# A change to a kernel

A Trainium2 kernel in raw Bass. Each change is traced through the code before it is run; then its result is given, and at the end why.

## The inputs

The reference program's inputs, by name, type and shape:

~~~text
L0_attn_x: float32 [1, 2048, 512]
L0_attn_w_qkv: float32 [512, 1536]
L0_attn_w_out: float32 [512, 512]
L0_attn_q_gain: float32 [16]
L0_ffn_gate_w: float32 [512, 8]
L0_ffn_w_gate: float32 [8, 512, 352]
L0_ffn_w_up: float32 [8, 512, 352]
L0_ffn_w_down: float32 [8, 352, 512]
L0_ffn_sw_gate: float32 [512, 704]
L0_ffn_sw_up: float32 [512, 704]
L0_ffn_sw_down: float32 [704, 512]
~~~

## The kernel

This version passes the check below. Parts that the changes do not touch are left out, as marked.

~~~python
from contextlib import ExitStack
import numpy as np
import concourse.bass as bass
import concourse.mybir as mybir
F32 = mybir.dt.float32
F32R = mybir.dt.float32r
BF16 = mybir.dt.bfloat16
I32 = mybir.dt.int32
U32 = mybir.dt.uint32
ALU = mybir.AluOpType
ACT = mybir.ActivationFunctionType
AX = mybir.AxisListType.X
P = 128
T, D = 2048, 512
NT, KC = T // P, D // P
HEADS, HD = 16, 32
HG = 4
NG = HEADS // HG
CH = 512
NC, TPC = T // CH, CH // P
E, TOPK, FH, FS = 8, 2, 352, 704
MAX_TILES = TOPK * T // P + E - 1
# ... lines 23 to 26 left out
STEP_AT = [0, 4, 12, 24, 40]
# ... lines 28 to 61 left out
def direct_of(g):
    return DIRECT_LAST if isinstance(g, int) and g == NG - 1 else DIRECT
# ... lines 64 to 66 left out
    at, at_first = table
# ... lines 68 to 88 left out
def build(nc, x, x_across, w_qkv, w_out, q_gain, gate_w, w_gate, w_up, w_down, sw_gate, sw_up, sw_down,
          rope_cos, rope_sin, numbers, out):
    with ExitStack() as ctx:
# ... lines 92 to 95 left out
        def at(name, offset, shape, dt):
            size = int(np.prod(shape[1:])) * (2 if dt == BF16 else 4)
            assert BASE + offset + size <= TOP, (name, offset, size)
            return nc.alloc_sbuf_tensor_at(name, shape, dt, offset=BASE + offset)
# ... lines 100 to 109 left out
        qk_even = at("qk_even", 176128, [P, 2, TPC, HG, HD], F32)
        qk_odd = at("qk_odd", 192512, [P, 2, TPC, HG, HD], F32)
        qk = [qk_even, qk_odd]
        squares = at("squares", 180224, [P, 2, TPC, HG, HD], F32)
        squares_third = at("squares_third", 69632, [P, 2, TPC, HG, HD], F32)
        squares_second = at("squares_second", 196608, [P, 2, TPC, HG, HD], F32)
        rope_prod = at("rope_prod", 207360, [P, 2, 2, TPC, HG // 2, HD // 2], F32)
        wqkv_raw = at("wqkv_raw", 129024, [P, KC, 3 * P], F32)
        turned_h = at("turned_h", 184320, [P, 2, CH], F32R)
        turned_l = at("turned_l", 188416, [P, 2, CH], F32R)
        y_norm = at("y_norm", 196608, [P, 2, CH], F32)
        inv_sum = at("inv_sum", 200704, [P, CH], F32)
        cos = at("cos", 202752, [P, NC, TPC, HD // 2], F32)
        sin = at("sin", 204800, [P, NC, TPC, HD // 2], F32)
        ident = at("ident", 209408, [P, P], F32)
        ident_b = at("ident_b", 206848, [P, P], BF16)
        mask_b = at("mask_b", 207104, [P, P], BF16)
        ones = at("ones", 209920, [P, HD], F32)
        gain = at("gain", 210048, [P, HEADS], F32)
        gain_abs = at("gain_abs", 210112, [P, HEADS], F32)
        shift = at("shift", 210176, [P, HEADS // 2], F32)
        sq_sum = at("sq_sum", 210208, [P, 2, TPC, HG], F32)
        inv_norm = at("inv_norm", 210464, [P, 2, TPC, HG], F32)
        newton = at("newton", 210592, [P, 2, TPC, HG], F32)
        shift_now = at("shift_now", 212128, [P, 2], F32)
        inv_col = at("inv_col", 210720, [P, CH // 32], F32)
        scores = ctx.enter_context(nc.psum_tensor("scores", [P, 2, 2, CH], F32))
        bank = [ctx.enter_context(nc.psum_tensor(f"bank{n}", [P, CH], F32)) for n in range(4)]
        y_ps, sums_ps, qkv_ps, turn_ps = bank
        y_dram = nc.dram_tensor("y_scratch", [NG, P, T], F32, kind="Internal").ap()
        turn_dram = nc.dram_tensor("turn_scratch", [NC, 2, 2, P, CH], F32, kind="Internal").ap()
        consts_ready, mask_filled = sem("consts_ready"), sem("mask_filled")
        tables_loaded = sem("tables_loaded")
        shift_steps, shift_copied = sem("shift_steps"), sem("shift_copied")
        x_loaded = [sem(f"x_loaded{n}") for n in range(len(X_UNITS))]
        xT_high, xT_low = sem("xT_high"), sem("xT_low")
        w_loaded, w_high, w_low = sem("w_loaded"), sem("w_high"), sem("w_low")
        qkv_done, qkv_copied = sem("qkv_done"), sem("qkv_copied")
        norm_steps, inv_normed, sums_inverted = sem("norm_steps"), sem("inv_normed"), sem("sums_inverted")
        normed = sem("normed")
        q_products, k_products, q_roped, k_roped = sem("q_products"), sem("k_products"), sem("q_roped"), sem("k_roped")
        turned, turn_high, turn_low = sem("turned"), sem("turn_high"), sem("turn_low")
        turn_stored = [sem(f"turn_stored{n}") for n in range(2)]
        q_stacked, k_stacked = sem("q_stacked"), sem("k_stacked")
        scores_ready, exp_done, pv_done = sem("scores_ready"), sem("exp_done"), sem("pv_done")
        masked, triangle_made = sem("masked"), sem("triangle_made")
        sum_dve, sum_pool = sem("sum_dve"), sem("sum_pool")
        sums_done, sums_read = sem("sums_done"), sem("sums_read")
        y_copied, y_ready = sem("y_copied"), sem("y_ready")
        y_stored = [sem(f"y_stored{n}") for n in range(2)]
        x1T_h = at("x1T_h", 0, [P, KC, T], F32R)
        x1T_l = at("x1T_l", 32768, [P, KC, T], F32R)
        x1 = at("x1", 65536, [P, NT, D], F32)
        x_res = at("x_res", 193536, [P, 4, D], F32)
        rows = at("rows", 106496, [P, 4, D], F32)
        y_raw = at("y_raw", 114688, [P, 4, NG, P], F32)
        wo_l = at("wo_l", 122880, [P, NG, D], F32R)
        gw_raw = at("gw_raw", 131072, [P, KC, E], F32)
        gw_split = at("gw_split", 131200, [P, KC, 2 * E], F32R)
        part = at("part", 201728, [2 * E, 2, CH], F32)
        wo_raw = at("wo_raw", 176128, [P, NG, D], F32)
        wo_h = at("wo_h", 185344, [P, NG, D], F32R)
        y_h = at("y_h", 98304, [P, 2, NG, P], F32R)
        y_l = at("y_l", 102400, [P, 2, NG, P], F32R)
        y_first = [at(f"y_first{n}", 8192 * (n // 2) + 4096 + 2048 * (n % 2), [P, NG, P], F32) for n in range(TPC)]
        x_first = [at(f"x_first{n}", 16384 + 8192 * (n // 2) + 4096 + 2048 * (n % 2), [P, D], F32) for n in range(TPC)]
        GATE, UP, DOWN = 0, 2 * KC * FH, 4 * KC * FH
        SLOT = 4 * KC * FH + 6 * D
        FIRST_H, SECOND_H = 2 * P + P // 2, 3 * P
        MIXED = P // 2
# ... lines 180 to 185 stand in the diff
        hid_h = at("hid_h", 189440, [P, 3, CH], F32R)
        hid_l = at("hid_l", 195584, [P, 3, CH], F32R)
        stage = at("stage", 201728, [P, 2, D], F32)
        R0 = 179200
        logits = at("logits", R0, [P, NT, E], F32)
        shares = at("shares", R0 + 512, [P, NT, E], F32)
        top_values = at("top_values", R0 + 1024, [P, NT, E], F32)
        top_index = at("top_index", R0 + 1536, [P, NT, E], U32)
        ended = at("ended", R0, [P, MAX_TILES, E - 1], F32)
        chosen = at("chosen", R0 + 2048, [P, TOPK, NT, E], F32)
        place = at("place", R0 + 3072, [P, NT, E], F32)
        earlier_b = at("earlier_b", R0 + 3584, [P, NT + 1, E], BF16)
        same_b = at("same_b", R0 + 3872, [P, E], BF16)
        scan = at("scan", R0 + 3904, [P, 4, E + 4], F32)
        placed = at("placed", R0 + 4096, [P, TOPK, NT, E], F32)
        totals_b = at("totals_b", R0 + 5888, [P, P], BF16)
        product = at("product", R0 + 5120, [P, NT, E], F32)
        chosen_b = at("chosen_b", R0 + 5632, [P, NT, E], BF16)
        row_max = at("row_max", 205824, [P, NT], F32)
        row_sum = at("row_sum", 205888, [P, NT], F32)
        top_float = at("top_float", 205952, [P, NT, TOPK], F32)
        place_float = at("place_float", 206080, [P, TOPK, NT], F32)
        tiles_int = at("tiles_int", 206208, [P, E], I32)
        tiles_of = at("tiles_of", 206240, [P, E], F32)
        tile_start = at("tile_start", 206336, [P, E], F32)
        tile_expert = at("tile_expert", 206368, [P, MAX_TILES], F32)
        weight = at("weight", 206528, [P, TOPK, NT], F32)
        x_tile = [at("x_tile0", 201728, [P, D], F32), at("x_tile1", 199424, [P, D], F32)]
        x_second = at("x_second", 203776, [P, D], F32)
        xt_h = at("xt_h", 185344, [P, KC, P], F32R)
        xt_l = at("xt_l", 187392, [P, KC, P], F32R)
        xt_second_h = at("xt_second_h", 189440, [P, KC, P], F32R)
        xt_second_l = at("xt_second_l", 191488, [P, KC, P], F32R)
        silu_t = at("silu_t", 193536, [P, FH], F32)
        hidden = at("hidden", 194944, [P, FH], F32)
        ht_h = at("ht_h", 196352, [P, 3, P], F32R)
        ht_l = at("ht_l", 197888, [P, 3, P], F32R)
        y_tile = at("y_tile", 189440, [P, 2, D], F32)
        extra = at("extra", 133120, [P, 4, TOPK, D], F32)
        stats = at("stats", 207360, [P, TPC, 6], F32)
        moments = at("moments", 207456, [P, TPC, 2], F32)
        var_eps = at("var_eps", 207488, [P, TPC], F32)
        rstd = at("rstd", 207616, [P, 2, TPC], F32)
        mean_over = at("mean_over", 207648, [P, 2, TPC], F32)
        ln_work = at("ln_work", 207552, [P, TPC], F32)
        minus_half = at("minus_half", 207680, [P, 1], F32)
        last_var = at("last_var", 207712, [P, TPC], F32)
        last_rstd = at("last_rstd", 207744, [P, TPC], F32)
        last_over = at("last_over", 207776, [P, TPC], F32)
        place_int = at("place_int", 210784, [P, TOPK, NT], I32)
        tile_slot = at("tile_slot", 210912, [P, MAX_TILES], I32)
        tile_needs = at("tile_needs", 211072, [P, MAX_TILES], I32)
        tile_numbers = at("tile_numbers", 211392, [P, MAX_TILES], F32)
        tri_b = at("tri_b", 211584, [P, P], BF16)
        ones_b = at("ones_b", 211840, [P, P], BF16)
        start_int = at("start_int", 212096, [P, E], I32)
        zeros = at("zeros", 212160, [P, P], F32)
        HC = [(0, P), (P, P), (2 * P, FH - 2 * P)]
        xs_dram = nc.dram_tensor("x_sorted", [MAX_TILES * P, D], F32, kind="Internal").ap()
        ys_dram = nc.dram_tensor("y_sorted", [MAX_TILES * P, D], F32, kind="Internal").ap()
        half_dram = nc.dram_tensor("first_half", [T, D], F32, kind="Internal").ap()
        lot0_high, lot0_low, ln_ready = sem("lot0_high"), sem("lot0_low"), sem("ln_ready")
        wo_loaded, wo_high, wo_low = sem("wo_loaded"), sem("wo_high"), sem("wo_low")
        y_loaded = [sem(f"y_loaded{n}") for n in range(4)]
        x_row_loaded = [sem(f"x_row_loaded{n}") for n in range(8)]
        y_high, y_low = sem("y_high"), sem("y_low")
        projected, res_added, ln_steps, x1_ready = sem("projected"), sem("res_added"), sem("ln_steps"), sem("x1_ready")
        x1_turned, x1T_high, x1T_low = sem("x1_turned"), sem("x1T_high"), sem("x1T_low")
        part_done, part_copied = sem("part_done"), sem("part_copied")
        logits_done, router_steps, router_exp, tables_made = sem("logits_done"), sem("router_steps"), sem("router_exp"), sem("tables_made")
        earlier_made, totalled, counted = sem("earlier_made"), sem("totalled"), sem("counted")
        ffn_loaded = [sem(f"ffn_loaded{n}") for n in range(3)]
        ffn_high, ffn_low = sem("ffn_high"), sem("ffn_low")
# ... lines 259 to 266 left out
        xs_turned, xt_high, xt_low = sem("xs_turned"), sem("xt_high"), sem("xt_low")
        tile_gated, tile_upped, tile_silu, tile_hidden = sem("tile_gated"), sem("tile_upped"), sem("tile_silu"), sem("tile_hidden")
# ... lines 269 to 288 left out
        gate_tile, up_tile, xt_ps, ht_ps, out_tile = scores[:, 0, 0], scores[:, 0, 1], scores[:, 1, 0], scores[:, 1, 1], bank[0]
        LOTS = E + 2
        PIECES = 3
        RAW_AT = [0, KC * FH, 2 * KC * FH]
        def slot_of(lot):
            return (lot + 1) % 2
        def weights_of(lot):
            if 0 < lot < LOTS - 1:
# ... lines 297 to 299 left out
        def raw_at(lot, piece):
            return (0, SECOND_H * KC, RAW_AT[2])[piece] if lot == LOTS - 1 else RAW_AT[piece]
        def areas_of(lot, piece):
            slot, start = slot_of(lot), raw_at(lot, piece)
            if lot == 0 and piece < 2:
                rows_ = raw[:, start:start + KC * FIRST_H].rearrange("p (k n) -> p k n", k=KC)
                full = [ffn_w[:, slot, f:f + 2 * KC * P].rearrange("p (k n) -> p k n", k=KC)
                        for f in ((GATE_0, UP_0)[piece] + low * 2 * KC * P for low in range(2))]
                mixed = [ffn_w[:, slot, f:f + KC * P].rearrange("p (k n) -> p k n", k=KC)[:, :, MIXED * piece:MIXED * (piece + 1)]
                         for f in (MIX_0 + low * KC * P for low in range(2))]
                return [(rows_[:, :, 0:2 * P], full), (rows_[:, :, 2 * P:FIRST_H], mixed)]
            if lot == 0:
                return [(raw[p0:p1, start + a:start + b], [ffn_w[p0:p1, slot, DOWN_0 + low * 3 * D + a:DOWN_0 + low * 3 * D + b] for low in range(2)])
                        for p0, p1, a, b in ((0, P, 0, 2 * D), (MIXED, P, 2 * D, 3 * D))]
            if lot == LOTS - 1 and piece < 2:
                n, first = KC * SECOND_H, (GATE_1, UP_1)[piece]
                return [(raw[:, start:start + n], [ffn_w[:, slot, first + low * n:first + (low + 1) * n] for low in range(2)])]
            if lot == LOTS - 1:
                return [(raw[:, start:start + 2 * D], [ffn_w[:, slot, DOWN_1 + low * 3 * D:DOWN_1 + low * 3 * D + 2 * D] for low in range(2)]),
                        (raw[:, start + 2 * D:start + 3 * D], [ffn_w[:, slot, DOWN_1 + 2 * D:DOWN_1 + 3 * D], spill[:]])]
            first = (GATE, UP, DOWN)[piece]
            n = KC * FH if piece < 2 else 3 * D
            r, full = FH - 2 * P, 2 * D
# ... lines 323 to 326 left out
            return [(raw[0:p, start + a:start + b],
                     [ffn_w[0:p, slot, first + low * n + a:first + low * n + b] for low in range(2)]) for p, a, b in cuts]
        def shared_chunks(half):
            return [(0, P), (0, P), (MIXED, P)] if half == 0 else [(0, P)] * 3
        def stationary(half, slot, which, low, k, hc):
            if half == 0 and hc == 2:
                first = MIX_0 + (low * KC + k) * P
            elif half == 0:
                first = (GATE_0, UP_0)[which] + (low * KC + k) * 2 * P + hc * P
            else:
                first = (GATE_1, UP_1)[which] + (low * KC + k) * SECOND_H + hc * P
            return ffn_w[:, slot, first:first + P]
        def shared_down(half, slot, low, hc):
            p0, p1 = shared_chunks(half)[hc]
            if half == 1 and (low, hc) == (1, 2):
                return spill[:]
            first = (DOWN_0, DOWN_1)[half] + (low * 3 + hc) * D
            return ffn_w[p0:p1, slot, first:first + D]
# ... lines 345 to 348 left out
        def load_piece(sp, lot, piece):
            if lot == 1:
                sp.wait_ge(lot0_low, piece + 1)
            if 1 < lot < LOTS - 1:
                sp.wait_ge(ffn_low, PIECES * (lot - 2) + piece + 1)
            if lot == LOTS - 1:
                sp.wait_ge(ffn_low, PIECES * (lot - 2) + (2, 3, 5)[piece])
# ... lines 356 to 359 left out
            else:
                sp.dma_start(to[:, 0:2 * D].rearrange("p (k n) -> p k n", k=2), src[0:2 * P].rearrange("(k p) n -> p k n", p=P)).then_inc(ffn_loaded[piece], 16)
                p0 = MIXED if lot == 0 else 0
                sp.dma_start(to[p0:p0 + src.shape[0] - 2 * P, 2 * D:3 * D], src[2 * P:]).then_inc(ffn_loaded[piece], 16)
        def tail_sync(sp):
            for n in range(2):
                sp.wait_ge(y_stored[n], 16 * NC * NG // 2)
            sp.wait_ge(y_ready, NC * NG)
            for t in range(TPC, 2 * TPC):
                load_x_row(sp, t)
            for t in range(2 * TPC, NT):
                if t >= TPC + 8:
                    sp.wait_ge(x1_ready, t - 7)
                load_x_row(sp, t)
                if t == 2 * TPC:
                    sp.wait_ge(sums_done, len(ADDING) * NG)
                    sp.wait_ge(wo_low, NG + 1)
                    for piece in range(PIECES):
                        load_piece(sp, 0, piece)
                sp.wait_ge(y_low, t - 3)
                sp.wait_ge(y_high, t - 3)
                load_y(sp, t)
            for piece in range(2):
                load_piece(sp, 1, piece)
            def store_half(t):
                sp.wait_ge(down_read, t + 1)
                sp.dma_start(half_dram[t * P:(t + 1) * P, :], stage[:, t % 2]).then_inc(half_stored[t % 2], 16)
            for t in range(TPC):
                store_half(t)
            for t in range(TPC, 2 * TPC):
                store_half(t)
            sp.wait_ge(router_steps, R_STEPS)
            load_piece(sp, 1, 2)
            wait_scattered(sp, SCATTER_ORDER[-1])
            for piece in range(PIECES):
                load_piece(sp, 2, piece)
            for n in range(2):
                sp.wait_ge(half_stored[n], 16 * STASHED // 2)
            sp.wait_ge(xs_first_loaded[1], 16 * KC)
            for c in range(STASHED // TPC):
                wait_scattered(sp, c)
                for t in range(TPC * c, TPC * (c + 1)):
                    sp.dma_start(x1[:, t], half_dram[t * P:(t + 1) * P, :]).then_inc(half_loaded, 16)
            for lot in range(3, LOTS):
                for piece in range(PIECES):
                    load_piece(sp, lot, piece)
            for t in list(range(NT - TPC)) + [NT - 2, NT - TPC, NT - 1]:
                if t <= NT - TPC:
                    sp.wait_ge(out_ready, t + 1)
                else:
                    sp.wait_ge(last_ready, t + 3 - NT)
                sp.dma_start(out_rows[t * P:(t + 1) * P, :], x1[:, t]).then_inc(out_stored, 16)
            sp.wait_ge(out_stored, 16 * NT)
        def tail_tensor(pe):
            pe.wait_ge(wo_high, NG + 1)
            pe.wait_ge(wo_low, NG + 1)
            for t in range(NT):
                pe.wait_ge(y_high, t + 1)
                pe.wait_ge(y_low, t + 1)
                if t >= 4:
                    pe.wait_ge(res_added, t - 3)
                for m, (ys, ws) in enumerate(((y_h, wo_h), (y_l, wo_h), (y_h, wo_l))):
                    for g in range(NG):
                        mm = nc.tensor.matmul(z_ps[t % 4], ys[:, t % 2, g, :], ws[:, g, :],
                                              start=(m == 0 and g == 0), stop=(m == 2 and g == NG - 1))
                mm.then_inc(projected, 1)
                if t >= TURN_LAG:
                    pe_turn_x1(pe, t - TURN_LAG)
                if t in PARTS_AT:
                    pe_parts(pe, PARTS_AT.index(t))
                if t - 1 in PARTS_AT:
                    pe_logits(pe, PARTS_AT.index(t - 1))
            for s in range(NT - TURN_LAG, NT - TPC):
                pe_turn_x1(pe, s)
# ... lines 434 to 440 stand in the diff
                step(engine, j, (j + 1) // 2, j % 2)
            pairs = (MAX_TILES - 7) // 2
            with engine.Fori(0, pairs) as pair:
                for odd in range(2):
                    step(engine, 2 * pair + (3 + odd), pair + 2, 1 - odd)
            for j in range(3 + 2 * pairs, MAX_TILES + 1):
                step(engine, j, (j + 1) // 2, j % 2)
        def is_tile(j):
            return not isinstance(j, int) or j < MAX_TILES
        def has_last(j):
# ... lines 451 to 499 stand in the diff
            return (xt_second_h, xt_second_l) if isinstance(i, int) and i == 1 else (xt_h, xt_l)
        def tile_product(to, slot, first, j):
            high, low_part = xt_of(j)
            for m, (xs, low) in enumerate(((high, 0), (low_part, 0), (high, 1))):
                for k in range(KC):
                    mm = nc.tensor.matmul(to[:, 0:FH], xs[:, k, :], moving(slot, first + (low * KC + k) * FH, FH),
                                          start=(m == 0 and k == 0), stop=(m == 2 and k == KC - 1))
            return mm
        def pe_turn_x1(pe, s):
            pe.wait_ge(x1_ready, s + 1)
            if s >= 2:
                pe.wait_ge(x1T_low, s - 1)
            for k in range(KC):
                mm = nc.tensor.transpose(x1T_ps[s % 2][:, k * P:(k + 1) * P], x1[:, s, k * P:(k + 1) * P], ident[:])
            mm.then_inc(x1_turned, 1)
        def pe_parts(pe, c):
            pe.wait_ge(x1T_high, TPC * (c + 1))
            pe.wait_ge(x1T_low, TPC * (c + 1))
            if c:
                pe.wait_ge(part_copied, c)
            for m, xs in enumerate((x1T_h, x1T_l)):
                for k in range(KC):
                    mm = nc.tensor.matmul(part_ps[0:2 * E, :], gw_split[:, k, :], xs[:, k, c * CH:(c + 1) * CH],
                                          start=(m == 0 and k == 0), stop=(m == 1 and k == KC - 1))
            mm.then_inc(part_done, 1)
        def pe_logits(pe, c):
            pe.wait_ge(part_copied, c + 1)
            for tt in range(TPC):
                t = TPC * c + tt
                mm = nc.tensor.transpose(logits_ps[:, 2 * E * t:2 * E * (t + 1)], part[:, c % 2, tt * P:(tt + 1) * P], ident[0:2 * E, 0:2 * E])
            mm.then_inc(logits_done, 1)
        def act_copy_parts(act, c):
            act.wait_ge(part_done, c + 1)
            if c >= 2:
# ... lines 534 to 540 stand in the diff
            if half == 0:
                pe.wait_ge(lot0_low, PIECES)
            for c in range(NC + 1):
                for hc, (p0, p1) in enumerate(shared_chunks(half)):
                    b = half * NC + c
                    if c < NC:
                        n = b * 3 + hc
                        if n >= 2:
                            pe.wait_ge(product_done, n - 1)
                        for which in range(1 if p0 else 2):
                            if half == 1 and c == 0 and hc == 0:
                                pe.wait_ge(ffn_low, PIECES * (lot - 1) + which + 1)
                            for m, (xs, low) in enumerate(((x1T_h, 0), (x1T_l, 0), (x1T_h, 1))):
                                for k in range(KC):
                                    mm = nc.tensor.matmul(scores[:, which, n % 2, :], stationary(half, slot, which, low, k, hc),
                                                          xs[:, k, c * CH:(c + 1) * CH],
                                                          start=(m == 0 and k == 0), stop=(m == 2 and k == KC - 1))
                            mm.then_inc(gated, 2 if p0 else 1)
                            if half == 0 and n == 2 and which == 0:
                                pe_parts(pe, 3)
                            if half == 1 and c == 0 and hc == 0 and which == 0:
                                pe_tile_down(pe, MAX_TILES)
                        if half == 0 and n == 0:
                            pe_parts(pe, 2)
                        if half == 0 and n < 2:
                            for s in range(NT - TPC + 2 * n, NT - TPC + 2 * n + 2):
                                pe_turn_x1(pe, s)
                        if half == 0 and 1 <= n < 3:
                            pe_logits(pe, n + 1)
                    if half == 1 and hc == 0 and c == 1:
                        pe.wait_ge(tile_copied, MAX_TILES)
                        pe.wait_ge(ffn_low, PIECES * lot)
                    if hc == 0 and 0 < c < NC:
                        for tt in range(TPC):
                            pe_shared_down(pe, half, slot, c - 1, tt, range(3))
                            if half == 0 and NC * (c - 1) + tt == TOTALS_AFTER:
                                pe_totals(pe)
                            if half == 0 and NC * (c - 1) + tt == COUNT_AFTER:
                                pe_count(pe)
                    if hc == 0 and c == NC:
                        for tt in range(2):
                            pe_shared_down(pe, half, slot, c - 1, tt, range(2))
                        for tt in range(2):
                            pe_shared_down(pe, half, slot, c - 1, tt, range(2, 3))
                        for tt in range(2, TPC):
                            pe_shared_down(pe, half, slot, c - 1, tt, range(3))
        def pe_shared_down(pe, half, slot, c, tt, parts):
            b = half * NC + c
            n = NC * b + tt
            if parts[0] == 0 and n >= 2:
                pe.wait_ge(down_read, n - 1)
            pe.wait_ge(hid_high, 3 * b + parts[-1] + 1)
            pe.wait_ge(hid_low, 3 * b + parts[-1] + 1)
            for k in parts:
                k0, k1 = shared_chunks(half)[k]
                for m, (hs, low) in enumerate(((hid_h, 0), (hid_l, 0), (hid_h, 1))):
                    mm = nc.tensor.matmul(bank[n % 2][:], hs[k0:k1, k, tt * P:(tt + 1) * P], shared_down(half, slot, low, k),
                                          start=(m == 0 and k == 0), stop=(m == 2 and k == 2))
            if parts[-1] == 2:
                mm.then_inc(down_done, 1)
        def pe_totals(pe):
            pe.wait_ge(router_steps, CHOSEN_STEPS)
            pe.wait_ge(tables_made, 1)
            nc.tensor.matmul(counts_ps[:, TOTALS:TOTALS + P], chosen_b[:].rearrange("p t e -> p (t e)"), ones_b[:],
                             start=True, stop=True).then_inc(totalled, 1)
        def pe_count(pe):
            pe.wait_ge(router_steps, TOTAL_STEPS)
            pe.wait_ge(earlier_made, 1)
            nc.tensor.matmul(counts_ps[:, 0:(NT + 1) * E], totals_b[:], earlier_b[:].rearrange("p t e -> p (t e)"), start=True, stop=False)
            nc.tensor.matmul(counts_ps[:, 0:NT * E], tri_b[:], chosen_b[:].rearrange("p t e -> p (t e)"), start=False, stop=True).then_inc(counted, 1)
# ... lines 611 to 617 left out
        def tail_scalar(act):
            for t in range(NT + 2):
# ... lines 620 to 624 left out
                if t in LOT0_HIGH_AT:
# ... lines 626 to 629 left out
                    for src, (high, low) in areas_of(0, piece):
# ... lines 631 to 638 left out
            each_tile(act, act_tile)
# ... lines 640 to 646 left out
        def load_x_tile(engine, to, first_row, landed):
            for q in range(KC):
                engine.dma_start(to[HD * q:HD * (q + 1)].rearrange("b (r n) -> b r n", r=KC),
                                 xs_dram[bass.ds(first_row, P), P * q:P * (q + 1)].rearrange("(r b) n -> b r n", b=HD)).then_inc(landed, 16)
        def act_split_x(act, i, odd):
            act.wait_ge(xs_turned, i + 1)
            if not isinstance(i, int) or i > 1:
                act.wait_ge(tile_upped, i)
            elif i:
# ... lines 656 to 658 left out
            nc.scalar.copy(by_token(xt_of(i)[0][:]), by_block(xt_ps)).then_inc(xt_high, 1)
            if not isinstance(i, int) or i + 2 < MAX_TILES:
                load_x_tile(act, x_tile[odd], (i + 2) * P, xs_loaded[odd])
        def act_tile(act, j, half, odd):
            if is_tile(j):
                act.wait_ge(tile_gated, j + 1)
                if has_last(j):
                    act.wait_ge(tile_hidden, j)
                nc.scalar.activation(silu_t[:], gate_tile[:, 0:FH], ACT.Silu).then_inc(tile_silu, 1)
            if has_last(j):
                act.wait_ge(hid_turned, j)
                if not isinstance(j, int) or j > 1:
                    act.wait_ge(tile_done, j)
                nc.scalar.copy(ht_h[:, 0:2], ht_ps[:, 0:2 * P].rearrange("p (k n) -> p k n", k=2))
                nc.scalar.copy(ht_h[0:FH - 2 * P, 2], ht_ps[0:FH - 2 * P, 2 * P:3 * P]).then_inc(ht_high, 1)
            if has_next(j):
                act_split_x(act, j + 1, 1 - odd)
            if has_last(j):
                act.wait_ge(tile_done, j + 1)
                if not isinstance(j, int) or j > 2:
                    act.wait_ge(ys_stored[1 - odd], 16 * half - 16)
                nc.scalar.copy(y_tile[:, 1 - odd], out_tile[:]).then_inc(tile_copied, 1)
                act.wait_ge(tile_copied, j)
                act.dma_start(ys_dram[bass.ds((j - 1) * P, P), :], y_tile[:, 1 - odd]).then_inc(ys_stored[1 - odd], 16)
# ... lines 683 to 690 left out
        def act_shared(act, half):
            for c in range(NC):
                b = half * NC + c
                for hc, (p0, p1) in enumerate(shared_chunks(half)):
# ... lines 695 to 698 left out
                    if half == 1 and n == 3 * NC:
                        act.wait_ge(ht_low, MAX_TILES)
                        for i in range(2):
                            act.wait_ge(ys_stored[i], 16 * ((MAX_TILES + 1 - i) // 2))
# ... lines 703 to 719 left out
                    if half == 0 and n == ROUTER_AT[0]:
                        act.wait_ge(router_steps, 6)
# ... lines 722 to 756 left out
        def tail_vector(dve):
            for t in range(NT + 2):
# ... lines 759 to 772 left out
                if t in LOT0_LOW_AT:
                    piece = LOT0_LOW_AT.index(t)
                    dve.wait_ge(lot0_high, piece + 1)
                    for src, (high, low) in areas_of(0, piece):
                        last = nc.vector.tensor_tensor(low, src, high.bitcast(F32), ALU.subtract)
                    last.then_inc(lot0_low, 1)
            dve_shared(dve, 0)
            each_tile(dve, dve_tile)
            dve_shared(dve, 1)
            first = slice(0, TPC - 1)
            dve.wait_ge(last_powered, 1)
            nc.vector.scalar_tensor_tensor(last_over[:, first], moments[:, first, 0], -1.0, last_rstd[:, first], ALU.mult, ALU.mult).then_inc(last_steps, 1)
# ... lines 785 to 820 left out
        def dve_turn_x(dve, i, half, odd):
            second = isinstance(i, int) and i == 1
            if isinstance(i, int) and i < 2:
                dve.wait_ge(xs_first_loaded[i], 16 * KC)
            else:
                dve.wait_ge(xs_loaded[odd], 16 * KC * half)
            if not isinstance(i, int) or i:
                dve.wait_ge(xt_low, i)
            else:
                dve.wait_ge(product_done, 3 * NC)
            nc.vector.transpose(xt_ps, (x_second if second else x_tile[odd])[:]).then_inc(xs_turned, 1)
        def dve_split_x(dve, i):
            dve.wait_ge(xt_high, i + 1)
            high, low = xt_of(i)
            nc.vector.tensor_tensor(by_token(low[:]), by_block(xt_ps), by_token(high[:].bitcast(F32)),
                                    ALU.subtract).then_inc(xt_low, 1)
        def dve_tile(dve, j, half, odd):
            if has_last(j):
# ... lines 839 to 841 left out
                nc.vector.tensor_tensor(ht_l[0:FH - 2 * P, 2], ht_ps[0:FH - 2 * P, 2 * P:3 * P],
                                        ht_h[0:FH - 2 * P, 2].bitcast(F32), ALU.subtract).then_inc(ht_low, 1)
            first = isinstance(j, int) and j == 0
            if has_next(j):
                dve_turn_x(dve, j + 1, half, 1 - odd)
            if first:
                dve_split_x(dve, 1)
            if is_tile(j):
                dve.wait_ge(tile_silu, j + 1)
                dve.wait_ge(tile_upped, j + 1)
                if has_last(j):
                    dve.wait_ge(hid_turned, j)
                nc.vector.tensor_tensor(hidden[:], silu_t[:], up_tile[:, 0:FH], ALU.mult).then_inc(tile_hidden, 1)
            if has_next(j) and not first:
# ... lines 856 to 952 left out
        R_STEPS = 40
        step = [0]
        def done(inst):
            inst.then_inc(router_steps, 1)
            step[0] += 1
            nc.vector.wait_ge(router_steps, step[0])
        def router(dve, part):
# ... lines 960 to 973 left out
            elif part == 1:
# ... lines 975 to 984 left out
            elif part == 2:
# ... lines 986 to 999 left out
            elif part == 3:
# ... lines 1001 to 1005 left out
            elif part == 4:
# ... lines 1007 to 1010 left out
            elif part == 5:
                done(ve.tensor_scalar(tile_start[:], scan[:, 3, 3:E + 3], 1.0, None, ALU.add))
                done(ve.tensor_copy(start_int[:], tile_start[:]))
                shape = [P, MAX_TILES, E - 1]
# ... lines 1015 to 1017 left out
            else:
                done(ve.tensor_copy(tile_slot[:], tile_expert[:]))
                done(ve.tensor_scalar(tile_slot[:], tile_slot[:], 1, None, ALU.bitwise_and))
                done(ve.tensor_scalar(tile_expert[:], tile_expert[:], 1.0, float(PIECES), ALU.add, ALU.mult))
                done(ve.tensor_copy(tile_needs[:], tile_expert[:]))
                assert step[0] == R_STEPS, step[0]
        def split_piece(pool, lot, piece):
            m = PIECES * (lot - 1) + piece
            pool.wait_ge(ffn_loaded[piece], (16 if piece < 2 else 32) * (lot + 1))
            if lot == LOTS - 1 and piece == 2:
                pool.wait_ge(half_stored[1], 16 * STASHED // 2)
            areas = areas_of(lot, piece)
            for src, (high, low) in areas:
# ... lines 1031 to 1034 left out
            for src, (high, low) in areas:
                last = nc.gpsimd.tensor_tensor(low, src, high.bitcast(F32), ALU.subtract)
            last.then_inc(ffn_low, 1)
        def pool_split_wo(pool, piece):
# ... lines 1039 to 1042 left out
            if piece < NG:
                raw_part, high, low = wo_raw[:, piece], wo_h[:, piece], wo_l[:, piece]
                one = ones[:, 0:1].broadcast_to([P, D])
            else:
                raw_part, high, low = gw_raw[:], gw_split[:, :, 0:E], gw_split[:, :, E:2 * E]
# ... lines 1048 to 1050 left out
            nc.gpsimd.tensor_tensor(low, raw_part, high.bitcast(F32), ALU.subtract).then_inc(wo_low, 1)
        def tail_gpsimd(pool):
# ... lines 1053 to 1059 left out
            pool.wait_ge(router_steps, 4)
            nc.gpsimd.affine_select(out=earlier_b[:], in_=same_b[:].unsqueeze(1).broadcast_to([P, NT + 1, E]), compare_op=ALU.is_gt, fill=0.0,
                                    base=0, pattern=[[E, NT + 1], [0, E]], channel_multiplier=-1).then_inc(earlier_made, 1)
            pool.wait_ge(router_steps, CHOSEN_STEPS)
            for piece in range(2):
                split_piece(pool, 1, piece)
            pool.wait_ge(router_steps, PLACE_STEPS)
            pool.wait_ge(zero_filled, 16 * MAX_TILES)
            sent = 0
            for c in SCATTER_ORDER:
                for t in range(TPC * c, TPC * (c + 1)):
                    for k in range(TOPK):
# ... lines 1072 to 1074 left out
                        nc.gpsimd.indirect_dma_start(out=xs_dram, out_offset=bass.IndirectOffsetOnAxis(ap=place_int[:, k, t:t + 1], axis=0),
# ... lines 1076 to 1083 left out
            pool.wait_ge(router_steps, R_STEPS)
            pool.wait_ge(down_done, NT)
            for lot in range(2, LOTS):
                if lot >= 3:
                    pool.wait_ge(tile_done, pool.value_load(start_int[0:1, lot - 2:lot - 1], min_val=1, max_val=MAX_TILES + 1))
                for piece in range(PIECES):
                    split_piece(pool, lot, piece)
            pool.wait_ge(tile_done, MAX_TILES + 1)
            for i in range(2):
                pool.wait_ge(ys_stored[i], 16 * ((MAX_TILES + 1 - i) // 2))
            for t in range(NT):
# ... lines 1095 to 1099 left out
                for k in range(TOPK):
                    nc.gpsimd.indirect_dma_start(out=extra[:, t % 4, k], out_offset=None, in_=ys_dram,
                                                 in_offset=bass.IndirectOffsetOnAxis(ap=place_int[:, k, t:t + 1], axis=0)).then_inc(gathered[t % 4], 16)
# ... lines 1103 to 1107 left out
        def later(g):
            return not isinstance(g, int) or g > 0
        def sums_before(g, i):
            return len(ADDING) * g + ADDING.index(i)
        def has_following(g):
            return not isinstance(g, int) or g + 1 < NG
# ... lines 1114 to 1130 left out
        def _(sp):
# ... lines 1132 to 1140 left out
            sp.dma_start(tile_numbers[:], numbers.rearrange("(a h) -> a h", a=1).broadcast_to([P, MAX_TILES])).then_inc(numbers_loaded, 16)
            def fill_zeros(part):
# ... lines 1143 to 1145 left out
                sp.dma_start(rows.rearrange("r d -> (r d)").rearrange("(p m n) -> p m n", p=P, n=P),
                             zeros[:].unsqueeze(1).broadcast_to([P, D // P, P])).then_inc(zero_filled, 16)
# ... lines 1148 to 1212 left out
        def pe_project(g, c, tt):
# ... lines 1214 to 1218 left out
            elif n >= 3:
# ... lines 1220 to 1224 left out
            for m, (xs, ws) in enumerate(((xT_h, wqkv_h), (xT_l, wqkv_h), (xT_h, wqkv_l))):
                if tt == 0 and c == 0 and m == 2:
                    nc.tensor.wait_ge(w_low, g + 1)
                for k in range(KC):
                    mm = nc.tensor.matmul(qkv_bank(n)[:, 0:3 * P], xs[:, k, tok], ws[:, k, :],
                                          start=(m == 0 and k == 0), stop=(m == 2 and k == KC - 1))
            mm.then_inc(qkv_done, 1)
        def pe_turn(g, c, which):
# ... lines 1233 to 1239 left out
            for tt in range(TPC):
                mm = nc.tensor.transpose(turn_ps[:, tt * P:(tt + 1) * P],
                                         qk[c % 2][:, which, tt].rearrange("p h d -> p (h d)"), ident[:])
            mm.then_inc(turned, 1)
        def pe_scores(g, slot):
# ... lines 1245 to 1251 left out
            for p in range(2):
                if later(g) or slot:
                    nc.tensor.wait_ge(exp_done, 2 * n + p - 1)
                elif p == 0:
# ... lines 1256 to 1258 left out
                for hh in range(2):
                    h = 2 * p + hh
                    by_product = slot in MASK_BY_PRODUCT
                    mm = nc.tensor.matmul(scores[:, p, hh, lo:CH], k_stack[0:3 * HD, h, j * P:(j + 1) * P],
                                          q_stack[0:3 * HD, i % 2, h, lo:CH], start=True, stop=not by_product)
                    if by_product:
                        mm = nc.tensor.matmul(scores[:, p, hh, lo:lo + P], ident_b[:], mask_b[:],
                                              start=False, stop=True)
                mm.then_inc(scores_ready, 1)
# ... lines 1268 to 1284 left out
        def pe_values(g, slot):
# ... lines 1286 to 1294 left out
            if slot in direct_of(g):
                first = min(direct_of(g) & set(range(STEP_AT[i], STEP_AT[i + 1]))) == slot
                if first and (later(g) or i):
                    nc.tensor.wait_ge(sums_read, step)
                for h in range(HG):
                    nc.tensor.matmul(sums_ps[HD * h:HD * (h + 1), lo:CH], ones[:], exponents(g, slot)[:, h, lo:CH],
                                     start=first, stop=(slot == last))
            for h in range(HG):
                mm = nc.tensor.matmul(y_ps[HD * h:HD * (h + 1), lo:CH],
                                      v_sb[:, j, HD * h:HD * (h + 1)], exponents(g, slot)[:, h, lo:CH],
                                      start=(slot == STEP_AT[i]), stop=(slot == last))
            mm.then_inc(pv_done, 1)
        def pe_sums(g, i):
            nc.tensor.wait_ge(sum_dve, added(g, STEP_AT[i + 1] - 1))
            for h in range(HG):
                mm = nc.tensor.matmul(sums_ps[HD * h:HD * (h + 1), :], ones[:], key_sum[:, h, :],
                                      start=False, stop=(STEP_AT[i + 1] - 1 not in direct_of(g)))
            mm.then_inc(sums_done, 1)
# ... lines 1313 to 1360 left out
        def act_copy_y(g, i):
# ... lines 1362 to 1365 left out
            elif i == 0:
# ... lines 1367 to 1385 left out
        def _(act):
            for kind, n in OPENING_HIGH:
                if kind == "x":
                    act_x_high(n)
                elif kind == "p":
# ... lines 1391 to 1393 left out
            def group(g):
# ... lines 1395 to 1398 left out
                nc.scalar.copy(shift_now[:], shift[:, bass.ds(2 * g, 2)]).then_inc(shift_copied, 1)
# ... lines 1400 to 1445 left out
        def dve_norms(g, c, inside=None):
# ... lines 1447 to 1455 left out
            nc.vector.tensor_tensor(inv_norm[:, 0], inv_norm[:, 0],
                                    gain[:, bass.ds(HG * g, HG)].unsqueeze(1).broadcast_to([P, TPC, HG]),
# ... lines 1458 to 1465 left out
        def rotate(engine, which, C, c, products, done):
            half, shape = HD // 2, [P, TPC, HG // 2, HD // 2]
            even, prod = qk[c % 2][:, which, :, 0::2, :], rope_prod[:, which]
            first, second = even[:, :, :, 0:half], even[:, :, :, half:HD]
# ... lines 1470 to 1472 left out
            engine.tensor_tensor(prod[:, 1], first, sn, ALU.mult)
            engine.tensor_tensor(first, first, cs, ALU.mult)
            engine.tensor_tensor(second, second, cs, ALU.mult).then_inc(products, 1)
            engine.wait_ge(products, C + 1)
            engine.tensor_tensor(first, first, prod[:, 0], ALU.subtract).then_inc(done, 1)
# ... lines 1478 to 1523 left out
        def _(dve):
            for kind, n in OPENING_LOW:
                if kind == "x":
                    dve_x_low(n)
                elif kind == "w":
                    dve_split_w(0)
                    dve_first_w_low()
                elif kind == "shift":
                    dve_shift(dve)
                elif kind == "norm":
                    dve_norms(0, n)
                elif kind == "rotate":
# ... lines 1536 to 1596 left out
def kernel(L0_attn_x, L0_attn_w_qkv, L0_attn_w_out, L0_attn_q_gain, L0_ffn_gate_w, L0_ffn_w_gate, L0_ffn_w_up,
# ... lines 1598 to 1600 left out
    half = HD // 2
# ... lines 1602 to 1605 left out
    def by_quarter(w):
        return w.reshape(E, KC, KC, HD, FH).transpose(0, 2, 1, 3, 4).reshape(E, D, FH)
    def by_row(table):
        return table.reshape(NT, P, half).transpose(1, 0, 2).reshape(P, NT * half)
    arrays = dict(x=L0_attn_x, x_across=x_across, w_qkv=w_grouped, w_out=L0_attn_w_out, q_gain=L0_attn_q_gain,
                  gate_w=L0_ffn_gate_w, w_gate=by_quarter(L0_ffn_w_gate), w_up=by_quarter(L0_ffn_w_up), w_down=L0_ffn_w_down,
                  sw_gate=L0_ffn_sw_gate, sw_up=L0_ffn_sw_up, sw_down=L0_ffn_sw_down,
                  rope_cos=by_row(np.cos(theta)), rope_sin=by_row(np.sin(theta)), numbers=np.arange(MAX_TILES, dtype=np.float32))
# ... lines 1614 to 1621 left out
~~~

## The check

Each version is built for the chip and then run in the instruction-level simulator with its race detector on. The run must end, and the outputs must be finite and agree with the reference within bounds. A version can fail by a data race, a semaphore race, a deadlock, NaN or inf, wrong values, a read of memory that it has not written, or a refusal by the build. The simulator fills memory that was never written with NaN and refuses most reads of bytes that still belong to an earlier tile. The race detector takes semaphore waits and drains, with what follows from them, as order. Queue order serves between TensorE's matmuls and transposes, except in the row-tile case below; on another engine it does not order a compute instruction's write after an earlier compute instruction's read, whatever the distance. It also counts as data races, when nothing orders them, two engines on one PSUM bank and 32-partition quadrant, reads included; two matmuls from different row tiles of one tiling mode into one bank and quadrant; and two Pool instructions in which different Q7 cores both read or both write the same 16 partitions, the cores being counted from each operand's start partition. A wait on an engine's compute instruction covers its earlier compute instructions. Most reads of SBUF or PSUM bytes last written under another tensor's name are refused, padding included.

## Change 1, to the kernel above

~~~diff
--- before.py
+++ after.py
@@ -180,6 +180,8 @@
         GATE_0, UP_0, MIX_0, DOWN_0 = 0, 4 * KC * P, 8 * KC * P, 10 * KC * P
         GATE_1, UP_1, DOWN_1 = 0, 2 * KC * SECOND_H, 4 * KC * SECOND_H
         ffn_w = at("ffn_w", 98304, [P, 2, SLOT], F32R)
+        weights_from = {first: at(f"weights_from{first}", 98304 + 4 * first, [P, 2, SLOT], F32R)
+                        for first in [GATE + n * FH for n in range(4 * KC)] + [DOWN + n * D for n in range(6)]}
         spill = at("spill", 203776, [P, D], F32R)
         raw = at("raw", 167936, [P, SLOT // 2], F32)
         silu = at("silu", 185344, [P, 2, CH], F32)
@@ -434,7 +436,8 @@
             pe_shared(pe, 0)
             pe.wait_ge(product_done, 3 * NC)
             pe.sem_inc(tile_done, 1)
-            each_tile(pe, pe_tile)
+            for j in range(MAX_TILES + 1):
+                pe_tile(pe, j)
             pe_shared(pe, 1)
         def each_tile(engine, step):
             for j in range(3):
@@ -451,49 +454,43 @@
             return not isinstance(j, int) or j > 0
         def has_next(j):
             return not isinstance(j, int) or j + 1 < MAX_TILES
-        def pe_tile(pe, j, half, odd):
-            if isinstance(j, int) and j == 0:
-                slot = slot_of(1)
+        slots = [slot_of(1)]
+        def pe_tile(pe, j):
+            if 0 < j < MAX_TILES:
+                if j == 1:
+                    pe.wait_ge(router_steps, R_STEPS)
+                needs = pe.value_load(tile_needs[0:1, j:j + 1], min_val=1, max_val=PIECES * LOTS)
+                slots.append(pe.value_load(tile_slot[0:1, j:j + 1], min_val=0, max_val=1))
+                pe.wait_ge(ffn_low, needs)
+                pe.wait_ge(tile_hidden, j)
+            elif j == 0:
                 pe.wait_ge(ffn_low, PIECES)
-                pe.wait_ge(xt_high, 1)
-                pe.wait_ge(xt_low, 1)
-                tile_product(gate_tile, slot, GATE, j).then_inc(tile_gated, 1)
-            elif is_tile(j):
-                if isinstance(j, int) and j == 1:
-                    pe.wait_ge(router_steps, R_STEPS)
-                needs = pe.value_load(tile_needs[0:1, bass.ds(j, 1)], min_val=1, max_val=PIECES * LOTS)
-                slot = pe.value_load(tile_slot[0:1, bass.ds(j, 1)], min_val=0, max_val=1)
-                pe.wait_ge(ffn_low, needs)
+            if j < MAX_TILES:
                 pe.wait_ge(xt_high, j + 1)
                 pe.wait_ge(xt_low, j + 1)
-                if has_last(j):
-                    pe.wait_ge(tile_silu, j)
+                tile_product(gate_tile, slots[j], GATE, j).then_inc(tile_gated, 1)
+            if j > 0:
+                if j == MAX_TILES:
                     pe.wait_ge(tile_hidden, j)
-                tile_product(gate_tile, slot, GATE, j).then_inc(tile_gated, 1)
-            if has_last(j):
-                pe.wait_ge(tile_hidden, j)
-                if not isinstance(j, int) or j > 1:
+                if j > 1:
                     pe.wait_ge(ht_low, j - 1)
                 for k, (k0, kn) in enumerate(HC):
                     mm = nc.tensor.transpose(ht_ps[0:kn, k * P:(k + 1) * P], hidden[:, k0:k0 + kn], ident[:])
                 mm.then_inc(hid_turned, 1)
-            if is_tile(j):
-                tile_product(up_tile, slot, UP, j).then_inc(tile_upped, 1)
-            if has_last(j) and is_tile(j):
-                pe_tile_down(pe, j)
+            if j < MAX_TILES:
+                tile_product(up_tile, slots[j], UP, j).then_inc(tile_upped, 1)
+                if j > 0:
+                    pe_tile_down(pe, j)
         def pe_tile_down(pe, j):
-            if isinstance(j, int) and j == 1:
-                slot_before = slot_of(1)
+            if j == 1:
                 pe.wait_ge(down_read, NT)
-            else:
-                slot_before = pe.value_load(tile_slot[0:1, bass.ds(j - 1, 1)], min_val=0, max_val=1)
             pe.wait_ge(ht_high, j)
             pe.wait_ge(ht_low, j)
-            if not isinstance(j, int) or j > 1:
+            if j > 1:
                 pe.wait_ge(tile_copied, j - 1)
             for m, (hs, low) in enumerate(((ht_h, 0), (ht_l, 0), (ht_h, 1))):
                 for k, (k0, kn) in enumerate(HC):
-                    mm = nc.tensor.matmul(out_tile[:], hs[0:kn, k, :], moving(slot_before, DOWN + (low * 3 + k) * D, D, kn),
+                    mm = nc.tensor.matmul(out_tile[:], hs[0:kn, k, :], moving(slots[j - 1], DOWN + (low * 3 + k) * D, D, kn),
                                           start=(m == 0 and k == 0), stop=(m == 2 and k == 2))
             mm.then_inc(tile_done, 1)
         def xt_of(i):
@@ -534,7 +531,7 @@
                 act.wait_ge(logits_done, c - 1)
             nc.scalar.copy(part[:, c % 2], part_ps[0:2 * E, :]).then_inc(part_copied, 1)
         def moving(slot, first, n, rows_=P):
-            return ffn_w[0:rows_, bass.ds(slot, 1), first:first + n].rearrange("p a n -> p (a n)")
+            return weights_from[first][0:rows_, bass.ds(slot, 1), 0:n].rearrange("p a n -> p (a n)")
         def pe_shared(pe, half):
             lot = half * (LOTS - 1)
             slot = slot_of(lot)
~~~

### Trace

1. The diff, hunk by hunk.
- Hunk 1 adds 22 SBUF tensors `weights_from{first}`, each `[P, 2, SLOT]` F32R, placed at `98304 + 4 * first`, over the bytes of `ffn_w`.
- Hunk 2 replaces `each_tile(pe, pe_tile)` by a Python loop over `j` in `range(MAX_TILES + 1)`, on TensorE only.
- Hunk 3 rewrites `pe_tile` for integer `j`, keeps loaded slots in the list `slots`, and drops `pe.wait_ge(tile_silu, j)`. It touches `tile_needs`, `tile_slot`, `ffn_low`, `tile_hidden`, `xt_high`, `xt_low`, `ht_low`.
- The end of hunk 3 makes `pe_tile_down` use `slots[j - 1]` in place of its own `value_load`.
- Hunk 4 makes `moving` read `weights_from[first][0:rows_, bass.ds(slot, 1), 0:n]` in place of `ffn_w[..., first:first + n]`.

2. Constants. `KC = 4`, `FH = 352`, `D = 512`, so `SLOT = 4*4*352 + 6*512 = 5632 + 3072 = 8704` elements. `GATE, UP, DOWN = 0, 2816, 5632`. `MAX_TILES = 2*2048//128 + 8 - 1 = 39`.

3. Hunk 1, space. Does any new tensor break `assert BASE + offset + size <= TOP`? Each has size `2 * 8704 * 4 = 69632` bytes. The largest key is `DOWN + 5*D = 8192`, offset `98304 + 32768 = 131072`, end 200704. The existing `zeros` ends at `212160 + 512 = 212672` and passes the same assert, so 200704 fits. The declared ranges run over `raw` (167936), `silu` and `xt_h` (185344), but only accessed bytes matter; step 5 finds those. Fixed-offset tensors already overlap, `qk_even` and `wo_raw` at 176128 among them, so placement by offset is not exclusive.

4. Hunk 4, keys. Is every `first` a key of the dictionary? `tile_product` asks for `first + (low * KC + k) * FH`. For GATE this is `n * 352` with n = 0..7; for UP it is `2816 + (0..7) * 352`, n = 8..15. The list `GATE + n * FH for n in range(16)` holds them all. `pe_tile_down` asks for `DOWN + (low * 3 + k) * D`, n = 0..5, the second list. No lookup fails.

5. Hunk 4, addresses. The slot step in both tensors is `SLOT` elements. The old byte is `98304 + 4 * (slot * 8704 + first + i)`; the new one is `98304 + 4 * first + 4 * (slot * 8704 + i)`. These are equal. For slot 1, `first = 8192`, n = 512, the read ends at `131072 + 34816 + 2048 = 167936`, the end of `ffn_w`. Each partition reads the same offsets as before, with the same dtype and 4-byte alignment, and stays in bounds.

6. Hunk 4, names. Who writes those bytes under the name `weights_from0` before its first read? The writers of the expert weights are in `split_piece`, which takes `areas = areas_of(lot, piece)`. For lots 1 to 8 that function returns `ffn_w[0:p, slot, first + low * n + a:first + low * n + b]`, and the printed write is `nc.gpsimd.tensor_tensor(low, src, high.bitcast(F32), ALU.subtract)`. The write of `high` is in left-out lines; its view comes from the same `ffn_w` expression. The diff does not change `areas_of`, and `weights_from` appears only in `moving`, as a matmul input. No instruction writes under any of the 22 names.

The first such read is at `j = 0`: `slots[0] = slot_of(1) = 0`, after `pe.wait_ge(ffn_low, 3)`, `xt_high >= 1` and `xt_low >= 1`. With `m = 0, k = 0` the matmul streams `weights_from0[0:128, 0, 0:352]`, offsets 98304 to 99712. Those bytes were last written by Pool as `ffn_w`, lot 1, piece 0. The check states that most reads of bytes last written under another tensor's name are refused, and nothing printed exempts this matmul's. `weights_from0` is a separate allocation with its own name, although it has the offset and shape of `ffn_w`. This read is refused on every schedule.

7. Is the point of step 6 reached? Everything TensorE does before it, the attention part, `tail_tensor`'s projection loop and `pe_shared(pe, 0)`, is unchanged; `stationary` and `shared_down` still index `ffn_w`. The waits at `j = 0` are the old ones. The run arrives there if the build succeeds.

8. Hunk 2, trips. The old `each_tile` ran j = 0..2, then `pairs = 16` pairs covering j = 3..34, then j = 35..39. The new loop covers 0..39 in the same order. The other engines keep `each_tile` and meet TensorE only through semaphore counts, which do not change: `tile_gated` and `tile_upped` reach 39, `hid_turned` 39, and `tile_done` 1 + 38 + 1 = 40 with the last down product in `pe_shared(pe, 1)`, equal to the `MAX_TILES + 1` that Pool waits for.

9. Hunk 3, the dropped wait. Can the gate product of tile j overwrite `gate_tile` while ScalarE still reads tile j − 1? ScalarE's Silu for tile j − 1 brings `tile_silu` to j. VectorE runs `dve.wait_ge(tile_silu, j + 1)` before the multiply that increments `tile_hidden`, so `tile_silu >= j` follows from `tile_hidden >= j`. TensorE keeps `pe.wait_ge(tile_hidden, j)` for j = 1..38, which carries that order. The same wait covers VectorE's read of `up_tile` and its write of `hidden`. At j = 39 the branch `if j == MAX_TILES` supplies `tile_hidden >= 39` before the transposes. At j = 20: `ffn_low >= needs`, `tile_hidden >= 20`, `xt_high, xt_low >= 21`, `ht_low >= 19`, as before.

10. Hunk 3, the list `slots`. It starts with one entry; j = 1..38 append one each, so `slots[j]` is tile j's slot. `pe_tile_down(pe, 1)` uses `slots[0] = 0`, the old `slot_of(1)`. `pe_tile_down(pe, 39)` uses `slots[38]`, the old `tile_slot[38]`. The loads follow `router_steps >= R_STEPS` from j = 1 on, so indices and order agree.

11. Registers at build. The unrolled loop issues 2 × 38 = 76 `value_load` calls, and the list keeps 38 slot values reachable in Python. In the instruction stream a slot value is used only in trips j and j + 1, and `needs` in one wait. The Trainium skill does not say how many registers TensorE's sequencer has or when one is freed, so a refusal here is possible and not shown by any printed line.

12. Weighing. Addresses, semaphore counts and the removed wait all close. A build refusal over registers would come earlier, but it rests on unknown behaviour of the builder. The fault of step 6 rests on printed lines and the stated rule, and occurs on every schedule. The forecast is that the build succeeds and the simulator stops at the first gate matmul of tile 0, refusing the read of `weights_from0` over bytes last written as `ffn_w`.

Verdict before the run: it reads memory that it has not written, or goes out of bounds (chance of passing: 9 in 100).

### Result

The version read memory that it had not written, or went out of bounds.

~~~text
RuntimeError: Attempt to read data for sbuf tensor weights_from0_107 (id: 64) accessed memory that's potentially conflicting with
  - ffn_w_106 (line 99, 
~~~

## Trying a fix

Step 6 found this fault: the message's `weights_from0_107` is its `weights_from0`, and `ffn_w_106` the tensor whose bytes it takes; the rest is cut. All 22 allocations share the slip, so their common line must supply views of `ffn_w`, the writers' name.

~~~diff
--- before.py
+++ after.py
@@ -181,5 +181,5 @@
         GATE_1, UP_1, DOWN_1 = 0, 2 * KC * SECOND_H, 4 * KC * SECOND_H
         ffn_w = at("ffn_w", 98304, [P, 2, SLOT], F32R)
-        weights_from = {first: at(f"weights_from{first}", 98304 + 4 * first, [P, 2, SLOT], F32R)
+        weights_from = {first: ffn_w[:, :, first:first + D]
                         for first in [GATE + n * FH for n in range(4 * KC)] + [DOWN + n * D for n in range(6)]}
         spill = at("spill", 203776, [P, D], F32R)
~~~

Every lookup now yields a view of `ffn_w`, so reads carry the name that wrote the bytes. The address stays `98304 + 4 * (slot * 8704 + first)`; the last view ends at 8192 + 512 = 8704, and `n` never exceeds 512. New risks are a runtime slice of an already sliced view and more address registers over the unrolled trips. The `tile_hidden` wait still orders Silu's read, so a pass is likely. Chance of passing: 83 in 100.

The patched version passed the check.

The run confirms that reads through views of `ffn_w` are accepted; the patched version was not run on a chip. Bytes, dtype and waits stay as in the failing version, so the patch quiets the check, by giving the reads the writer's name. It gives up the 22 separate allocations and keeps the keyed lookup, the unrolled loop and `slots`. No other printed place reads through those names. No hunk was tested alone.

## Why change 1 failed

The check's stated rule decides the case: most reads of bytes last written under another tensor's name are refused, this matmul's among them. The original `moving` sliced `ffn_w`, the tensor that `areas_of` hands to `split_piece`, so reader and writer shared one name.

By the code, only the checker objects. The failing read addressed the same bytes with the same dtype, after `pe.wait_ge(ffn_low, PIECES)`. The failing version was not run on a chip either.

The trace in hindsight. Step 6 decided it. Step 11 is false for one tile: `slots[38]` is used in trip 38 and then by `pe_tile_down(pe, MAX_TILES)` inside `pe_shared(pe, 1)`, not in trip 39, which has no down product. That does not touch the fault.

Step 6 rested on left-out lines for the write of `high`; the message confirms `ffn_w` as the conflicting tensor. Step 11's doubt about registers for 76 `value_load` calls is settled: the build succeeded and the run reached the refused read. The patched version keeps the unrolled loop, the `slots` list and the dropped `tile_silu` wait and passes, so the conclusions of steps 8 to 10 hold under the check.

To carry over. When a change adds a fixed-offset tensor over an existing one and moves a read to the new name, find the last write of those bytes before each read and see that it is made under that name. Equal addresses do not satisfy this check, while a slice of the written tensor did.
